# Attention scores rebuilt as two matmuls per head pair over packed high and low operands, with a matching rework of the q and k staging

A Trainium2 kernel in raw Bass, reviewed for correctness before it was run.

## The reference

~~~python
import numpy as np
import jax
import jax.numpy as jnp
def _softmax(x, axis=-1):
    return jax.nn.softmax(x, axis=axis)
def _gelu(x):
    return jax.nn.gelu(x, approximate=True)
def _silu(x):
    return jax.nn.silu(x)
def _sigmoid(x):
    return jax.nn.sigmoid(x)
def _layernorm(x, axis=-1, eps=1e-05):
    m = jnp.mean(x, axis=axis, keepdims=True)
    v = jnp.var(x, axis=axis, keepdims=True)
    return (x - m) / jnp.sqrt(v + eps)
def _scatter_add(tgt, idx, src, axis=0):
    return tgt.at[idx].add(src)
def _segment_sum(src, seg, n):
    return jax.ops.segment_sum(src, seg, n)
kernel_name = 'mk_adj_resnorm_d1_adj_r2_5a28fe'
def setup_inputs(seed: int=0):
    np.random.seed(seed)
    _w = jnp.asarray
    def _rec_inputs():
        import jax
        import jax.numpy as jnp
        _gk = jax.random.key(seed)
        x = 7.22e-05 + 1 * jax.random.normal(jax.random.fold_in(_gk, 1), (128, 128, 512), jnp.float32)
        _a = jax.random.bernoulli(jax.random.fold_in(_gk, 2), 0.125, (128, 128, 128))
        _a = jnp.logical_or(_a, jnp.swapaxes(_a, -1, -2))
        _a = jnp.logical_or(_a, jnp.eye(128, dtype=bool))
        _af = _a.astype(jnp.float32)
        _af = _af * jax.random.uniform(jax.random.fold_in(_gk, 3), (128, 128, 128), jnp.float32, 0.05, 4.42607)
        adj = _af
        return (x, adj)
    x, adj = _rec_inputs()
    def _L0_gnn_setup():
        import jax, jax.numpy as jnp
        import numpy as np
        NUM_HEADS = 16
        key = jax.random.key(seed)
        ks = jax.random.split(key, 7)
        B, N, D = (16, 256, 512)
        return {'x': jax.random.normal(ks[0], (B, N, D), dtype=jnp.float32), 'spatial_encoding': jax.random.normal(ks[1], (B, N, N), dtype=jnp.float32), 'edge_encoding': jax.random.normal(ks[2], (B, N, N), dtype=jnp.float32), 'Wq': jax.random.normal(ks[3], (D, D), dtype=jnp.float32) * D ** (-0.5), 'Wk': jax.random.normal(ks[4], (D, D), dtype=jnp.float32) * D ** (-0.5), 'Wv': jax.random.normal(ks[5], (D, D), dtype=jnp.float32) * D ** (-0.5), 'Wo': jax.random.normal(ks[6], (D, D), dtype=jnp.float32) * D ** (-0.5)}
    _L0_gnn_all = _L0_gnn_setup()
    _L0_gnn_in = {k: v for k, v in _L0_gnn_all.items() if k in ('Wq', 'Wk', 'Wv', 'Wo')}
    del _L0_gnn_all
    return {'x': x, 'adj': adj, 'L0_gnn_Wq': _L0_gnn_in['Wq'], 'L0_gnn_Wk': _L0_gnn_in['Wk'], 'L0_gnn_Wv': _L0_gnn_in['Wv'], 'L0_gnn_Wo': _L0_gnn_in['Wo']}
def reference(x, adj, L0_gnn_Wq, L0_gnn_Wk, L0_gnn_Wv, L0_gnn_Wo):
    import jax
    import jax.numpy as jnp
    def _L0_gnn_ref(x, spatial_encoding, edge_encoding, Wq, Wk, Wv, Wo):
        import jax, jax.numpy as jnp
        import numpy as np
        NUM_HEADS = 16
        B, N, D = x.shape
        H = NUM_HEADS
        hd = D // H
        scale = D ** (-0.5)
        def split_heads(t):
            return t.reshape(B, N, H, hd).transpose(0, 2, 1, 3)
        q = split_heads(x @ Wq.T)
        k = split_heads(x @ Wk.T)
        v = split_heads(x @ Wv.T)
        bias = (spatial_encoding + edge_encoding)[:, None]
        a = jnp.einsum('bhnd,bhmd->bhnm', q, k) * scale + bias
        row_nonzero = jnp.any(a != 0, axis=-1, keepdims=True)
        a = jnp.where(row_nonzero, a, -jnp.inf)
        p = jax.nn.softmax(a, axis=-1)
        p = jnp.where(jnp.isnan(p), 0.0, p)
        o = jnp.einsum('bhnm,bhmd->bhnd', p, v)
        o = o.transpose(0, 2, 1, 3).reshape(B, N, D)
        return o @ Wo.T
    x = _layernorm(x + _L0_gnn_ref(x, adj, adj, L0_gnn_Wq, L0_gnn_Wk, L0_gnn_Wv, L0_gnn_Wo), axis=-1)
    return x
_drawn_inputs = setup_inputs
def setup_inputs(seed=0):
    import zlib
    import numpy as np
    out = dict(_drawn_inputs(seed))
    spreads = {}
    factors = {}
    for name, (base, spread) in spreads.items():
        noise = np.random.default_rng([zlib.crc32(name.encode()), seed]).standard_normal(out[name].shape)
        drawn = base * np.exp(spread * noise) if base else spread * noise
        out[name] = jnp.asarray(drawn.astype(out[name].dtype))
    for name, factor in factors.items():
        out[name] = (out[name] * factor).astype(out[name].dtype)
    return out
~~~

## The kernel before

This version passed the check below.

~~~python
from contextlib import ExitStack
import concourse.bass as bass
from concourse import mybir
F32 = mybir.dt.float32
F32R = mybir.dt.float32r
ALU = mybir.AluOpType
ACT = mybir.ActivationFunctionType
AX = mybir.AxisListType
P = 128
GRAPHS = 128
NODES = 128
D = 512
HEADS = 16
HD = D // HEADS
CH = D // P
TILES = CH
TH = HEADS // TILES
GG = 4
GROUPS = GRAPHS // GG
SPG = TILES * GG
PAIR = 2
STEPS = PAIR * SPG
ITERS = GROUPS // PAIR
SCALE = float(D) ** -0.5
EPS = 1e-5
BIG = 3.0e38
INF = float("inf")
PLAN = [("q", 1, 0), ("v", 0, 1), ("v", 1, 1), ("k", 2, 0),
        ("q", 2, 0), ("o", 0, -1), ("o", 1, -1), ("k", 3, 0),
        ("q", 3, 0), ("o", 2, -1), ("o", 3, -1), ("k", 0, 1),
        ("q", 0, 1), ("v", 2, 1), ("v", 3, 1), ("k", 1, 1)]
FIRST = [("k", 0), ("q", 0), ("v", 0), ("v", 1), ("v", 2), ("v", 3), ("k", 1)]
ORDER = "kqvo"
WEIGHT = {"q": 0, "k": 1, "v": 2, "o": 3}
SPLIT_STEPS = (9, 10, 13, 14)
ADJ_AT = 13
LN_LAG = 6
DRAIN = 10 + LN_LAG + 1
class Step:
    def __init__(self, m, r):
        self.m, self.r = m, r
        self.r16 = r % SPG
        self.par = (r // SPG) % PAIR
        self.t = self.r16 // GG
        self.i = r % GG
    def times(self, per, const):
        return self.m * per + const
    def _count(self, per, const, most):
        n = self.m * per + const
        if isinstance(self.m, int) and not 0 < n <= most:
            return None
        return n
    def quad(self, lag):
        return self._count(STEPS, self.r - lag + 1, GROUPS * SPG)
    def phase(self, lag):
        return self._count(PAIR * TILES, self.r // GG - lag + 1, GROUPS * TILES)
    def group(self, ahead):
        return self._count(PAIR, self.r // SPG + ahead + 1, GROUPS)
    def product(self, lag):
        r = self.r - lag
        kind, index, ahead = PLAN[r % SPG]
        g = r // SPG + ahead
        n = self._count(PAIR * GG, GG * g + index + 1, GRAPHS)
        return None if n is None else (kind, index, g % PAIR, n)
def o_slot(tile, par):
    return tile if tile or not par else TILES
def build(nc, xt_d, x_d, adj_d, wq_d, wk_d, wv_d, wo_d, out_d):
    ctx = ExitStack()
    with ctx:
        def sb(name, shape, dt=F32):
            return ctx.enter_context(nc.sbuf_tensor(name, shape, dt))
        def bank(name):
            return ctx.enter_context(nc.psum_tensor(name, [P, 512], F32))
        def sem(name):
            return ctx.enter_context(nc.semaphore(name))
        w_hi = sb("w_hi", [P, 4, CH, D], F32R)
        w_lo = sb("w_lo", [P, 4, CH, D], F32R)
        xt_raw = sb("xt_raw", [P, 2, 512])
        xt_hi = sb("xt_hi", [P, PAIR, CH, 512], F32R)
        xt_lo = sb("xt_lo", [P, PAIR, CH, 512], F32R)
        q_hi = sb("q_hi", [P, 2, 512], F32R)
        q_lo = sb("q_lo", [P, 2, 512], F32R)
        k_hi = sb("k_hi", [P, 512], F32R)
        k_lo = sb("k_lo", [P, 512], F32R)
        kd_hi = sb("kd_hi", [P, 2, GG, TH * NODES], F32R)
        kd_lo = sb("kd_lo", [P, 2, GG, TH * NODES], F32R)
        v_sb = sb("v_sb", [P, PAIR, GG, D])
        x_sb = sb("x_sb", [P, GG, D])
        adj_sb = sb("adj_sb", [P, PAIR, GG, NODES])
        neg_a = sb("neg_a", [P, 2, TH, NODES])
        e_sb = sb("e_sb", [P, 2, TH, NODES])
        e_t = sb("e_t", [P, 2, TH, NODES])
        o_hi = sb("o_hi", [P, TILES + 1, 512], F32R)
        o_lo = sb("o_lo", [P, TILES + 1, 512], F32R)
        ident = sb("ident", [P, P])
        constants = sb("constants", [P, 5])
        ones, eps, minus_half, one_and_half, minus_one = (constants[:, c:c + 1] for c in range(5))
        neg_max = sb("neg_max", [P, 2, TH])
        neg_min = sb("neg_min", [P, 2, TH])
        sums = sb("sums", [P, 2, TH])
        recip = sb("recip", [P, 2, TH])
        abs_max = sb("abs_max", [P, 2, TH])
        nonzero = sb("nonzero", [P, 2, TH])
        r_inv = sb("r_inv", [P, 2, TH])
        ln_stats = sb("ln_stats", [P, 6])
        mean_var = sb("mean_var", [P, GG, 2])
        ln_tmp = sb("ln_tmp", [P, 7])
        rstd = sb("rstd", [P, GG])
        shift = sb("shift", [P, GG])
        ps_w = [bank("ps_w0"), bank("ps_w1")]
        ps_s = [bank("ps_s0"), bank("ps_s1")]
        ps_t = [bank("ps_t0"), bank("ps_t1")]
        ps_o = [bank("ps_o0"), bank("ps_o1")]
        consts = sem("consts")
        CONSTS = 7
        zeroed = sem("zeroed")
        w_loaded = {(kind, c): sem(f"w{kind}_loaded{c}") for kind in ORDER for c in range(CH)}
        w_hi_done = sem("w_hi_done")
        w_lo_done = sem("w_lo_done")
        xt_staged = {(g, c): sem(f"xt_staged{g}{c}") for g in range(PAIR) for c in range(CH)}
        xt_loaded = [sem(f"xt_loaded{n}") for n in range(2)]
        x_loaded = sem("x_loaded")
        adj_loaded = [sem(f"adj_loaded{n}") for n in range(PAIR)]
        adj_done = sem("adj_done")
        xt_hi_done = sem("xt_hi_done")
        xt_lo_done = sem("xt_lo_done")
        made = {kind: sem(f"{kind}_made") for kind in "qkvo"}
        v_copied = sem("v_copied")
        q_hi_done = sem("q_hi_done")
        q_lo_done = sem("q_lo_done")
        k_hi_done = sem("k_hi_done")
        k_lo_done = sem("k_lo_done")
        kd_done = sem("kd_done")
        scores_done = sem("scores_done")
        biased = sem("biased")
        min_done = sem("min_done")
        exp_done = sem("exp_done")
        turned = sem("turned")
        turned_copied = sem("turned_copied")
        values_done = sem("values_done")
        abs_done = sem("abs_done")
        nonzero_done = sem("nonzero_done")
        recip_done = sem("recip_done")
        r_done = sem("r_done")
        normalised = sem("normalised")
        o_hi_done = sem("o_hi_done")
        o_lo_done = sem("o_lo_done")
        added = sem("added")
        stats_done = sem("stats_done")
        mean_done = sem("mean_done")
        pool_step = sem("pool_step")
        rstd_done = sem("rstd_done")
        normed = sem("normed")
        stored = sem("stored")
        def iterations(eng, step):
            for r in range(STEPS):
                step(Step(0, r))
            with eng.Fori(1, ITERS - 1) as m:
                for r in range(STEPS):
                    step(Step(m, r))
            for r in range(STEPS + DRAIN):
                step(Step(ITERS - 1, r))
        w_stage = {"k": v_sb[:, 1], "q": x_sb[:, :, :], "v": v_sb[:, 0], "o": v_sb[:, 1]}
        xt_stage = {(g, c): buffer[:, c % 2].rearrange("p a b -> p (a b)")
                    for g, c, buffer in ((0, 0, neg_a), (0, 1, neg_a), (0, 2, e_sb), (0, 3, e_sb), (1, 0, e_t), (1, 1, e_t))}
        xt_stage[1, 2] = xt_raw[:, 0, :]
        xt_stage[1, 3] = xt_raw[:, 1, :]
        block = ctx.enter_context(nc.Block())
        @block.sync
        def _(sp):
            def stage_w(kind, c):
                sp.dma_start(w_stage[kind][:, c], {"q": wq_d, "k": wk_d, "v": wv_d, "o": wo_d}[kind][:, c]
                             ).then_inc(w_loaded[kind, c], 16)
            def stage_chunk(g, c):
                sp.dma_start(xt_stage[g, c], xt_d[g, c]).then_inc(xt_staged[g, c], 16)
            for c in range(CH):
                stage_chunk(0, c)
                stage_w("k", c)
            for c in range(CH):
                stage_w("q", c)
            for c in range(CH):
                stage_w("v", c)
            sp.dma_start(adj_sb[:, 0], adj_d[0]).then_inc(adj_loaded[0], 16)
            for c in range(CH):
                stage_chunk(1, c)
            for c in range(CH):
                if c == 0:
                    sp.wait_ge(w_hi_done, CH)
                    sp.wait_ge(w_lo_done, CH)
                stage_w("o", c)
            def step(s):
                g = s.r // SPG
                for c in range(CH):
                    if s.r16 == (0 if c < 2 else SPLIT_STEPS[c - 2] + 2) and (n := s.group(2)) is not None:
                        before = s.times(PAIR * CH, CH * (g + 2) + c - 1)
                        sp.wait_ge(xt_hi_done, before)
                        sp.wait_ge(xt_lo_done, before)
                        sp.dma_start(xt_raw[:, c % 2, :], xt_d[n - 1, c]).then_inc(xt_loaded[c % 2], 16)
                if s.r16 == 0 and (n := s.group(1)) is not None:
                    if (n1 := s.quad(1)) is not None:
                        sp.wait_ge(biased, n1)
                    sp.dma_start(adj_sb[:, 1 - s.par], adj_d[n - 1]).then_inc(adj_loaded[1 - s.par], 16)
                if (p := s.product(LN_LAG)) is not None and p[0] == "o":
                    sp.wait_ge(normed, p[3])
                    sp.dma_start(out_d[s.times(PAIR, (s.r - LN_LAG) // SPG - 1), :, p[1], :],
                                 x_sb[:, p[1], :]).then_inc(stored, 16)
                if s.r16 == 1 and (n := s.group(-1)) is not None:
                    if s.group(-2) is not None:
                        sp.wait_ge(stored, s.times(16 * GG * PAIR, 16 * GG * (g - 1)))
                    sp.dma_start(x_sb[:, :, :], x_d[n - 1]).then_inc(x_loaded, 16)
            sp.wait_ge(w_hi_done, 2 * CH)
            sp.wait_ge(w_lo_done, 2 * CH)
            iterations(sp, step)
            sp.wait_ge(stored, 16 * GRAPHS)
        @block.gpsimd
        def _(pool):
            pool.memset(ident[:, :], 0.0).then_inc(consts, 1)
            pool.memset(ones, 1.0).then_inc(consts, 1)
            pool.memset(eps, EPS).then_inc(consts, 1)
            pool.memset(minus_half, -0.5).then_inc(consts, 1)
            pool.memset(one_and_half, 1.5).then_inc(consts, 1)
            pool.memset(minus_one, -1.0).then_inc(consts, 1)
            pool.memset(kd_hi[:, :, :, :].bitcast(F32), 0.0).then_inc(zeroed, 1)
            pool.wait_ge(consts, 6)
            pool.affine_select(out=ident[:, :], in_=ident[:, :], compare_op=ALU.not_equal, fill=1.0,
                               base=0, pattern=[[-1, P]], channel_multiplier=1).then_inc(consts, 1)
            def spread(slot):
                for dense, diagonal in ((k_hi, kd_hi), (k_lo, kd_lo)):
                    for h in range(TH):
                        rows = slice(HD * h, HD * (h + 1))
                        out = diagonal[rows, slot, :, h * NODES:(h + 1) * NODES]
                        block = dense[rows, :].bitcast(F32).rearrange("p (g n) -> p g n", g=GG)
                        if dense is k_hi and h == 0:
                            pool.tensor_tensor(out, block, constants[rows, 0:1].unsqueeze(2).to_broadcast([HD, GG, NODES]),
                                               ALU.mult)
                        else:
                            last = pool.tensor_scalar(out, block, 1.0, 0.0, ALU.mult, ALU.add)
                last.then_inc(kd_done, 1)
            pool.wait_ge(zeroed, 2)
            pool.wait_ge(consts, CONSTS)
            pool.wait_ge(k_hi_done, 1)
            pool.wait_ge(k_lo_done, 1)
            spread(0)
            def latest(s, kind, lag):
                for more in range(lag, lag + 2 * SPG):
                    if (p := s.product(more)) is not None and p[0] == kind:
                        return p[3]
            def step(s):
                g = s.r // SPG
                def min_count(const):
                    n = s.times(PAIR * CH, const)
                    return min(n, CH * GROUPS) if isinstance(n, int) else n
                if s.r16 - 1 in SPLIT_STEPS and s.group(2) is not None:
                    c = SPLIT_STEPS.index(s.r16 - 1)
                    n = s.times(PAIR * CH, CH * (g + 2) + c + 1)
                    pool.wait_ge(kd_done, latest(s, "k", 2))
                    pool.wait_ge(xt_hi_done, n)
                    pool.tensor_tensor(xt_lo[:, s.par, c, :], xt_raw[:, c % 2, :],
                                       xt_hi[:, s.par, c, :].bitcast(F32), ALU.subtract).then_inc(xt_lo_done, 1)
                if (p := s.product(1)) is not None and p[0] == "k":
                    pool.wait_ge(k_hi_done, p[3])
                    pool.wait_ge(k_lo_done, p[3])
                    if (n1 := s.quad(1)) is not None:
                        pool.wait_ge(scores_done, n1)
                    pool.wait_ge(xt_lo_done, min_count(CH * (g + 2) + sum(step + 1 <= s.r16 for step in SPLIT_STEPS)))
                    if (n1 := latest(s, "o", 4)) is not None:
                        pool.wait_ge(rstd_done, n1)
                    spread(p[1] % 2)
                if (p := s.product(3)) is not None and p[0] == "o":
                    i = p[1]
                    ve, minus_mean, y, vy, vyy, half, rest = (ln_tmp[:, c:c + 1] for c in range(7))
                    before = GG * ((s.r - 3) // SPG - 1) + i
                    def own(c):
                        pool.wait_ge(pool_step, s.times(8 * PAIR * GG, 8 * before + c))
                    pool.wait_ge(kd_done, latest(s, "k", 1))
                    if not (isinstance(p[3], int) and p[3] == 1):
                        pool.wait_ge(rstd_done, p[3] - 1)
                    pool.wait_ge(mean_done, p[3])
                    pool.tensor_tensor(ve, mean_var[:, i, 1:2], eps, ALU.add).then_inc(pool_step, 1)
                    pool.tensor_tensor(minus_mean, mean_var[:, i, 0:1], minus_one, ALU.mult).then_inc(pool_step, 1)
                    own(1)
                    pool.tensor_tensor(y, ve, minus_half, ALU.pow).then_inc(pool_step, 1)
                    own(3)
                    pool.tensor_tensor(vy, ve, y, ALU.mult).then_inc(pool_step, 1)
                    own(4)
                    pool.tensor_tensor(vyy, vy, y, ALU.mult).then_inc(pool_step, 1)
                    own(5)
                    pool.tensor_tensor(half, vyy, minus_half, ALU.mult).then_inc(pool_step, 1)
                    own(6)
                    pool.tensor_tensor(rest, half, one_and_half, ALU.add).then_inc(pool_step, 1)
                    own(7)
                    pool.tensor_tensor(rstd[:, i:i + 1], y, rest, ALU.mult).then_inc(pool_step, 1)
                    own(8)
                    pool.tensor_tensor(shift[:, i:i + 1], minus_mean, rstd[:, i:i + 1], ALU.mult).then_inc(rstd_done, 1)
            iterations(pool, step)
        @block.tensor
        def _(pe):
            def split_product(out, chunks, lhs_hi, lhs_lo, rhs_hi, rhs_lo, before=None):
                for c in range(chunks):
                    if before:
                        before(c)
                    pe.matmul(out, lhs_lo(c), rhs_hi(c), start=(c == 0), stop=False)
                    pe.matmul(out, lhs_hi(c), rhs_lo(c), start=False, stop=False)
                for c in range(chunks):
                    last = pe.matmul(out, lhs_hi(c), rhs_hi(c), start=False, stop=(c == chunks - 1))
                return last
            def weight_product(kind, index, par, out, before=None):
                w, cols = WEIGHT[kind], slice(index * P, (index + 1) * P)
                if kind in "qk":
                    last = split_product(out, CH, lambda c: w_hi[:, w, c, cols], lambda c: w_lo[:, w, c, cols],
                                         lambda c: xt_hi[:, par, c, :], lambda c: xt_lo[:, par, c, :], before)
                elif kind == "v":
                    last = split_product(out, CH, lambda c: xt_hi[:, par, c, cols], lambda c: xt_lo[:, par, c, cols],
                                         lambda c: w_hi[:, w, c, :], lambda c: w_lo[:, w, c, :], before)
                else:
                    last = split_product(out, CH, lambda c: o_hi[:, o_slot(c, par), cols],
                                         lambda c: o_lo[:, o_slot(c, par), cols],
                                         lambda c: w_hi[:, w, c, :], lambda c: w_lo[:, w, c, :], before)
                last.then_inc(made[kind], 1)
            released = {"v": v_copied, "k": k_lo_done, "q": q_lo_done, "o": added}
            for u, (kind, index) in enumerate(FIRST):
                def before(c):
                    n = CH * ORDER.index(kind) + c + 1
                    if kind == "k":
                        pe.wait_ge(xt_hi_done, c + 1)
                        pe.wait_ge(xt_lo_done, c + 1)
                    pe.wait_ge(w_hi_done, n)
                    pe.wait_ge(w_lo_done, n)
                if u >= 2:
                    k2, i2 = FIRST[u - 2]
                    pe.wait_ge(released[k2], i2 + 1)
                weight_product(kind, index, 0, ps_w[(u + 1) % 2][:, :], before if index == 0 else None)
            pe.wait_ge(consts, CONSTS)
            def step(s):
                b = s.r % 2
                if s.quad(0) is not None:
                    if s.i == 0:
                        pe.wait_ge(kd_done, s.phase(0))
                        pe.wait_ge(q_lo_done, s.phase(0))
                    if (n := s.quad(2)) is not None:
                        pe.wait_ge(biased, n)
                    slot, nodes = s.t % 2, slice(s.i * NODES, (s.i + 1) * NODES)
                    split_product(ps_s[b][:, :], 1, lambda c: q_hi[:, slot, nodes], lambda c: q_lo[:, slot, nodes],
                                  lambda c: kd_hi[:, slot, s.i, :], lambda c: kd_lo[:, slot, s.i, :]
                                  ).then_inc(scores_done, 1)
                if (n := s.quad(2)) is not None:
                    if (n4 := s.quad(4)) is not None:
                        pe.wait_ge(turned_copied, n4)
                    pe.wait_ge(normalised, n)
                    for h in range(TH):
                        last = pe.transpose(ps_t[b][:, h * P:(h + 1) * P], e_sb[:, b, h, :], ident[:, :])
                    last.then_inc(turned, 1)
                if (p := s.product(0)) is not None:
                    kind, index, par, n = p
                    for lag in range(2, SPG, 2):
                        if (p2 := s.product(lag)) is not None:
                            pe.wait_ge(released[p2[0]], p2[3])
                            break
                    if kind == "v" and index == 0:
                        pe.wait_ge(xt_hi_done, s.times(PAIR * CH, CH * (s.r // SPG + 2)))
                        pe.wait_ge(xt_lo_done, s.times(PAIR * CH, CH * (s.r // SPG + 2)))
                    if kind == "o" and index == 0:
                        if not isinstance(s.m, int) or s.m == 0:
                            pe.wait_ge(w_hi_done, 4 * CH)
                            pe.wait_ge(w_lo_done, 4 * CH)
                        pe.wait_ge(o_hi_done, s.times(PAIR * TILES, TILES * (s.r // SPG)))
                        pe.wait_ge(o_lo_done, s.times(PAIR * TILES, TILES * (s.r // SPG)))
                    weight_product(kind, index, par, ps_w[b][:, :])
                if (n := s.quad(2)) is not None:
                    r2 = s.r - 2
                    par, t, i = (r2 // SPG) % PAIR, (r2 % SPG) // GG, r2 % GG
                    if r2 % SPG < GG:
                        pe.wait_ge(v_copied, s.times(PAIR * GG, GG * (r2 // SPG) + i + 1))
                    if i == 0 and (n1 := s.phase(2)) is not None:
                        pe.wait_ge(o_lo_done, n1)
                    pe.wait_ge(turned_copied, n)
                    for h in range(TH):
                        cols = slice((TH * t + h) * HD, (TH * t + h + 1) * HD)
                        last = pe.matmul(ps_o[(r2 // GG) % 2][HD * h:HD * (h + 1), i * P:(i + 1) * P], v_sb[:, par, i, cols],
                                         e_t[:, b, h, :], start=True, stop=True)
                    last.then_inc(values_done, 1)
            iterations(pe, step)
        @block.scalar
        def _(act):
            def copy(out, in_, scale=1.0):
                return act.activation(out, in_, ACT.Copy, scale=scale)
            def take(kind, index, par, n, in_, later):
                act.wait_ge(made[kind], n)
                if kind == "v":
                    copy(v_sb[:, par, index, :], in_).then_inc(v_copied, 1)
                elif kind == "q":
                    copy(q_hi[:, index % 2, :], in_, SCALE).then_inc(q_hi_done, 1)
                elif kind == "k":
                    if later:
                        act.wait_ge(kd_done, n - 1)
                    copy(k_hi[:, :], in_).then_inc(k_hi_done, 1)
            def weight_hi(kind, c):
                act.wait_ge(w_loaded[kind, c], 16)
                copy(w_hi[:, WEIGHT[kind], c, :], w_stage[kind][:, c]).then_inc(w_hi_done, 1)
            def staged_hi(g, c):
                act.wait_ge(xt_staged[g, c], 16)
                copy(xt_hi[:, g, c, :], xt_stage[g, c]).then_inc(xt_hi_done, 1)
            def first(u):
                kind, index = FIRST[u]
                take(kind, index, 0, index + 1, ps_w[(u + 1) % 2][:, :], False)
            for c in range(CH):
                staged_hi(0, c)
                weight_hi("k", c)
            for c in range(CH):
                weight_hi("q", c)
            first(0)
            for c in range(CH):
                weight_hi("v", c)
            first(1)
            first(2)
            for c in range(CH):
                staged_hi(1, c)
            first(3)
            for c in range(CH):
                weight_hi("o", c)
            first(4)
            first(5)
            def step(s):
                b = s.r % 2
                if (p := s.product(1)) is not None and p[0] != "o":
                    kind, index, par, n = p
                    if isinstance(s.m, int) and s.m == 0 and (kind, par, index) == ("v", 1, 0):
                        act.wait_ge(w_lo_done, 4 * CH)
                    take(kind, index, par, n, ps_w[1 - b][:, :], True)
                if (n := s.quad(2)) is not None:
                    if (n4 := s.quad(4)) is not None:
                        act.wait_ge(values_done, n4)
                    act.wait_ge(turned, n)
                    copy(e_t[:, b].rearrange("p a b -> p (a b)"), ps_t[b][:, :]).then_inc(turned_copied, 1)
                if (n := s.quad(0)) is not None:
                    if (n2 := s.quad(2)) is not None:
                        act.wait_ge(turned, n2)
                    act.wait_ge(biased, n)
                    for h in range(TH):
                        last = act.activation(e_sb[:, b, h, :], neg_a[:, b, h, :], ACT.Exp, scale=-1.0,
                                              bias=neg_max[:, b, h:h + 1],
                                              accum_out=sums[:, b, h:h + 1])
                    last.then_inc(exp_done, 1)
                if s.r16 in SPLIT_STEPS and s.group(2) is not None:
                    c = SPLIT_STEPS.index(s.r16)
                    g = s.r // SPG
                    if c == 0:
                        act.wait_ge(made["q"], s.times(PAIR * TILES, TILES * (g + 1)))
                    act.wait_ge(xt_loaded[c % 2], s.times(16 * PAIR * 2, 16 * (2 * g + c // 2 + 1)))
                    copy(xt_hi[:, s.par, c, :], xt_raw[:, c % 2, :]).then_inc(xt_hi_done, 1)
                if s.i == 2 and (n := s.phase(1)) is not None:
                    f = s.r // GG - 1
                    g, t = f // TILES, f % TILES
                    free = s._count(PAIR * GG, GG * (g if t else g - 1), GRAPHS)
                    if free is not None:
                        act.wait_ge(made["o"], free)
                    act.wait_ge(values_done, s.quad(3))
                    copy(o_hi[:, o_slot(t, g % PAIR), :], ps_o[f % 2][:, :]).then_inc(o_hi_done, 1)
                if (p := s.product(LN_LAG)) is not None and p[0] == "o":
                    act.wait_ge(rstd_done, p[3])
                    row = x_sb[:, p[1], :]
                    act.activation(row, row, ACT.Identity, scale=rstd[:, p[1]:p[1] + 1],
                                   bias=shift[:, p[1]:p[1] + 1]).then_inc(normed, 1)
            iterations(act, step)
        @block.vector
        def _(dve):
            def rest(out, whole, hi):
                return dve.tensor_tensor(out, whole, hi.bitcast(F32), ALU.subtract)
            def x_lo(par, c, n, whole):
                dve.wait_ge(xt_hi_done, n)
                rest(xt_lo[:, par, c, :], whole, xt_hi[:, par, c, :]).then_inc(xt_lo_done, 1)
            def double_adj(par):
                adj = adj_sb[:, par].rearrange("p a b -> p (a b)")
                dve.tensor_scalar(adj, adj, 2.0, None, ALU.mult).then_inc(adj_done, 1)
            def take_lo(kind, index, n, in_, later):
                if kind == "q":
                    dve.wait_ge(q_hi_done, n)
                    dve.scalar_tensor_tensor(out=q_lo[:, index % 2, :], in0=in_, scalar=SCALE,
                                             in1=q_hi[:, index % 2, :].bitcast(F32), op0=ALU.mult,
                                             op1=ALU.subtract).then_inc(q_lo_done, 1)
                elif kind == "k":
                    if later:
                        dve.wait_ge(kd_done, n - 1)
                    dve.wait_ge(k_hi_done, n)
                    rest(k_lo[:, :], in_, k_hi[:, :]).then_inc(k_lo_done, 1)
            def weight_lo(kind, c):
                dve.wait_ge(w_hi_done, CH * ORDER.index(kind) + c + 1)
                w = WEIGHT[kind]
                rest(w_lo[:, w, c, :], w_stage[kind][:, c], w_hi[:, w, c, :]).then_inc(w_lo_done, 1)
            dve.memset(kd_lo[:, :, :, :].bitcast(F32), 0.0).then_inc(zeroed, 1)
            for c in range(CH):
                x_lo(0, c, c + 1, xt_stage[0, c])
                weight_lo("k", c)
            for c in range(CH):
                weight_lo("q", c)
            take_lo("k", 0, 1, ps_w[1][:, :], False)
            for c in range(CH):
                weight_lo("v", c)
            take_lo("q", 0, 1, ps_w[0][:, :], False)
            for c in range(CH):
                x_lo(1, c, CH + c + 1, xt_stage[1, c])
            for c in range(CH):
                weight_lo("o", c)
            dve.wait_ge(adj_loaded[0], 16)
            double_adj(0)
            def step(s):
                b = s.r % 2
                g = s.r // SPG
                if s.i == 3 and (n := s.phase(1)) is not None:
                    f = s.r // GG - 1
                    slot = o_slot(f % TILES, (f // TILES) % PAIR)
                    dve.wait_ge(o_hi_done, n)
                    rest(o_lo[:, slot, :], ps_o[f % 2][:, :], o_hi[:, slot, :]).then_inc(o_lo_done, 1)
                if (n := s.quad(0)) is not None:
                    dve.wait_ge(scores_done, n)
                    if s.r16 == 0:
                        dve.wait_ge(adj_done, s.group(0))
                    if (n2 := s.quad(2)) is not None:
                        dve.wait_ge(exp_done, n2)
                aggr = (p := s.product(3)) is not None and p[0] == "o"
                if aggr:
                    dve.wait_ge(stats_done, p[3])
                a = 1 - b
                def bias(h):
                    return dve.tensor_tensor_reduce(
                        out=neg_a[:, b, h, :], in0=ps_s[b][:, h * NODES:(h + 1) * NODES],
                        in1=adj_sb[:, s.par, s.i, :], scale=-1.0, scalar=INF, op0=ALU.add, op1=ALU.min,
                        accum_out=neg_max[:, b, h:h + 1])
                if (n := s.quad(1)) is not None:
                    n3 = s.quad(3)
                    if n3 is not None:
                        dve.wait_ge(abs_done, n3)
                    dve.wait_ge(biased, n)
                    dve.tensor_reduce(neg_min[:, a], neg_a[:, a], AX.X, ALU.max).then_inc(min_done, 1)
                    if n3 is not None:
                        dve.wait_ge(r_done, n3)
                    dve.wait_ge(exp_done, n)
                    dve.reciprocal(recip[:, a], sums[:, a]).then_inc(recip_done, 1)
                if s.quad(0) is not None:
                    bias(0)
                if aggr:
                    dve.bn_aggr(mean_var[:, p[1], :], ln_stats[:, :]).then_inc(mean_done, 1)
                if (n := s.quad(1)) is not None:
                    if n3 is not None:
                        dve.wait_ge(nonzero_done, n3)
                    dve.wait_ge(min_done, n)
                    dve.scalar_tensor_tensor(out=abs_max[:, a], in0=neg_max[:, a], scalar=-1.0, in1=neg_min[:, a],
                                             op0=ALU.mult, op1=ALU.max).then_inc(abs_done, 1)
                if s.quad(0) is not None:
                    bias(1)
                if (n := s.quad(1)) is not None:
                    dve.wait_ge(abs_done, n)
                    dve.tensor_scalar(nonzero[:, a], abs_max[:, a], 0.0, None, ALU.is_gt).then_inc(nonzero_done, 1)
                if s.quad(0) is not None:
                    bias(2)
                if (n := s.quad(1)) is not None:
                    if n3 is not None:
                        dve.wait_ge(normalised, n3)
                    dve.wait_ge(nonzero_done, n)
                    dve.wait_ge(recip_done, n)
                    dve.scalar_tensor_tensor(out=r_inv[:, a], in0=recip[:, a], scalar=0.0, in1=nonzero[:, a],
                                             op0=ALU.max, op1=ALU.mult).then_inc(r_done, 1)
                if s.quad(0) is not None:
                    bias(3).then_inc(biased, 1)
                if (n := s.quad(1)) is not None:
                    dve.wait_ge(r_done, n)
                    dve.scalar_tensor_tensor(out=e_sb[:, a], in0=e_sb[:, a], scalar=BIG,
                                             in1=r_inv[:, a].unsqueeze(2).to_broadcast([P, TH, NODES]),
                                             op0=ALU.min, op1=ALU.mult).then_inc(normalised, 1)
                if (p := s.product(1)) is not None:
                    kind, index, par, n = p
                    if kind == "o":
                        if index == 0:
                            dve.wait_ge(x_loaded, s.times(16 * PAIR, 16 * ((s.r - 1) // SPG)))
                        dve.wait_ge(made["o"], n)
                        row = x_sb[:, index, :]
                        dve.tensor_tensor(row, ps_w[1 - b][:, :], row, ALU.add).then_inc(added, 1)
                    else:
                        take_lo(kind, index, n, ps_w[1 - b][:, :], True)
                if (p := s.product(2)) is not None and p[0] == "o":
                    n = p[3]
                    dve.wait_ge(added, n)
                    if not (isinstance(n, int) and n == 1):
                        dve.wait_ge(mean_done, n - 1)
                    dve.bn_stats(ln_stats[:, :], x_sb[:, p[1], :]).then_inc(stats_done, 1)
                if s.r16 == ADJ_AT and s.group(1) is not None:
                    dve.wait_ge(adj_loaded[1 - s.par], s.times(16, 16 * (s.par + 1)))
                    double_adj(1 - s.par)
            iterations(dve, step)
def kernel(x, adj, L0_gnn_Wq, L0_gnn_Wk, L0_gnn_Wv, L0_gnn_Wo):
    import numpy as np
    import concourse.bacc as bacc
    from concourse.bass_utils import run_bass_kernel_spmd
    x, adj = np.asarray(x), np.asarray(adj)
    def turned(w):
        return np.ascontiguousarray(np.asarray(w).T.reshape(CH, P, D).transpose(1, 0, 2))
    xg = x.reshape(GROUPS, GG, NODES, D)
    arrays = {
        "xt": np.ascontiguousarray(xg.reshape(GROUPS, GG * NODES, CH, P).transpose(0, 2, 3, 1)),
        "x": np.ascontiguousarray(xg.transpose(0, 2, 1, 3)),
        "adj": np.ascontiguousarray(adj.reshape(GROUPS, GG, NODES, NODES).transpose(0, 2, 1, 3)),
        "wq": turned(L0_gnn_Wq),
        "wk": turned(L0_gnn_Wk),
        "wv": turned(L0_gnn_Wv),
        "wo": turned(L0_gnn_Wo),
    }
    nc = bacc.Bacc("TRN2", target_bir_lowering=False, num_devices=1)
    aps = [nc.dram_tensor(name, a.shape, F32, kind="ExternalInput").ap() for name, a in arrays.items()]
    out = nc.dram_tensor("out", [GROUPS, NODES, GG, D], F32, kind="ExternalOutput").ap()
    build(nc, *aps, out)
    r = run_bass_kernel_spmd(nc, [arrays], core_ids=[0])
    got = r.results[0]["out"]
    return np.ascontiguousarray(got.transpose(0, 2, 1, 3)).reshape(GRAPHS, NODES, D)
~~~

## The change

The score product kept q and k as high and low float32r parts and ran three matmuls of width 512 against two block-diagonal k buffers. The new version works on pairs of heads. The 64 rows a pair leaves idle carry the cross term, so one matmul of `q_mix` against `k_mix` gives low-high plus high-low, and a second of zero-padded `q_hi` against the same `k_mix` adds high-high. GpSimd places the moved blocks, signalled by `k_mixed` and `q_mixed`. The aim is less TensorE work and less SBUF at the same precision.

~~~diff
--- before.py
+++ after.py
@@ -14,8 +14,10 @@
 HD = D // HEADS
 CH = D // P
 TILES = CH
 TH = HEADS // TILES
+PAIRS = TH // 2
+HALF = P // 2
 GG = 4
 GROUPS = GRAPHS // GG
 SPG = TILES * GG
 PAIR = 2
@@ -77,14 +79,13 @@
         w_lo = sb("w_lo", [P, 4, CH, D], F32R)
         xt_raw = sb("xt_raw", [P, 2, 512])
         xt_hi = sb("xt_hi", [P, PAIR, CH, 512], F32R)
         xt_lo = sb("xt_lo", [P, PAIR, CH, 512], F32R)
-        q_hi = sb("q_hi", [P, 2, 512], F32R)
-        q_lo = sb("q_lo", [P, 2, 512], F32R)
+        q_hi = sb("q_hi", [P, 2, PAIRS, 512], F32R)
+        q_mix = sb("q_mix", [P, 2, PAIRS, 512], F32R)
         k_hi = sb("k_hi", [P, 512], F32R)
         k_lo = sb("k_lo", [P, 512], F32R)
-        kd_hi = sb("kd_hi", [P, 2, GG, TH * NODES], F32R)
-        kd_lo = sb("kd_lo", [P, 2, GG, TH * NODES], F32R)
+        k_mix = sb("k_mix", [P, 2, GG, PAIRS, 2 * NODES], F32R)
         v_sb = sb("v_sb", [P, PAIR, GG, D])
         x_sb = sb("x_sb", [P, GG, D])
         adj_sb = sb("adj_sb", [P, PAIR, GG, NODES])
         neg_a = sb("neg_a", [P, 2, TH, NODES])
@@ -129,9 +130,10 @@
         q_hi_done = sem("q_hi_done")
         q_lo_done = sem("q_lo_done")
         k_hi_done = sem("k_hi_done")
         k_lo_done = sem("k_lo_done")
-        kd_done = sem("kd_done")
+        k_mixed = sem("k_mixed")
+        q_mixed = sem("q_mixed")
         scores_done = sem("scores_done")
         biased = sem("biased")
         min_done = sem("min_done")
         exp_done = sem("exp_done")
@@ -219,61 +221,90 @@
             pool.memset(eps, EPS).then_inc(consts, 1)
             pool.memset(minus_half, -0.5).then_inc(consts, 1)
             pool.memset(one_and_half, 1.5).then_inc(consts, 1)
             pool.memset(minus_one, -1.0).then_inc(consts, 1)
-            pool.memset(kd_hi[:, :, :, :].bitcast(F32), 0.0).then_inc(zeroed, 1)
+            pool.memset(q_hi[:, :, :, :].bitcast(F32), 0.0).then_inc(zeroed, 1)
+            pool.memset(k_mix[:, 0].bitcast(F32), 0.0).then_inc(zeroed, 1)
             pool.wait_ge(consts, 6)
             pool.affine_select(out=ident[:, :], in_=ident[:, :], compare_op=ALU.not_equal, fill=1.0,
                                base=0, pattern=[[-1, P]], channel_multiplier=1).then_inc(consts, 1)
-            def spread(slot):
-                for dense, diagonal in ((k_hi, kd_hi), (k_lo, kd_lo)):
-                    for h in range(TH):
-                        rows = slice(HD * h, HD * (h + 1))
-                        out = diagonal[rows, slot, :, h * NODES:(h + 1) * NODES]
-                        block = dense[rows, :].bitcast(F32).rearrange("p (g n) -> p g n", g=GG)
-                        if dense is k_hi and h == 0:
-                            pool.tensor_tensor(out, block, constants[rows, 0:1].unsqueeze(2).to_broadcast([HD, GG, NODES]),
-                                               ALU.mult)
-                        else:
-                            last = pool.tensor_scalar(out, block, 1.0, 0.0, ALU.mult, ALU.add)
-                last.then_inc(kd_done, 1)
-            pool.wait_ge(zeroed, 2)
+            def place(parts):
+                for n, (out, in_) in enumerate(parts):
+                    in_ = in_.bitcast(F32).rearrange("p (g n) -> p g n", g=GG)
+                    if n == 0:
+                        one = constants[0:HD, 0:1]
+                        pool.tensor_tensor(out, in_, one.unsqueeze(2).to_broadcast([HD, GG, NODES]), ALU.mult)
+                    else:
+                        last = pool.tensor_scalar(out, in_, 1.0, 0.0, ALU.mult, ALU.add)
+                return last
+            def mix_k(slot):
+                parts = []
+                for p in range(PAIRS):
+                    for j in range(2):
+                        home = HALF * p + HD * j
+                        away = HALF * (1 - p) + HD * j
+                        cols = slice(j * NODES, (j + 1) * NODES)
+                        parts.append((k_mix[home:home + HD, slot, :, p, cols], k_hi[home:home + HD, :]))
+                        parts.append((k_mix[away:away + HD, slot, :, p, cols], k_lo[home:home + HD, :]))
+                place(parts).then_inc(k_mixed, 1)
+            def mix_q(slot):
+                parts = []
+                for p in range(PAIRS):
+                    for j in range(2):
+                        home = HALF * p + HD * j
+                        away = HALF * (1 - p) + HD * j
+                        parts.append((q_mix[away:away + HD, slot, p, :].rearrange("p (g n) -> p g n", g=GG),
+                                      q_hi[home:home + HD, slot, p, :]))
+                place(parts).then_inc(q_mixed, 1)
+            pool.wait_ge(zeroed, 3)
             pool.wait_ge(consts, CONSTS)
             pool.wait_ge(k_hi_done, 1)
             pool.wait_ge(k_lo_done, 1)
-            spread(0)
+            mix_k(0)
+            pool.wait_ge(q_hi_done, 1)
+            mix_q(0)
             def latest(s, kind, lag):
                 for more in range(lag, lag + 2 * SPG):
                     if (p := s.product(more)) is not None and p[0] == kind:
                         return p[3]
             def step(s):
                 g = s.r // SPG
+                def parts_placed(lag):
+                    pool.wait_ge(k_mixed, latest(s, "k", lag))
+                    pool.wait_ge(q_mixed, latest(s, "q", lag))
+                def wide_done():
+                    split = sum(step + 1 <= s.r16 for step in SPLIT_STEPS)
+                    pool.wait_ge(xt_lo_done, min_count(CH * (g + 2) + split))
+                    if (n1 := latest(s, "o", 4)) is not None:
+                        pool.wait_ge(rstd_done, n1)
                 def min_count(const):
                     n = s.times(PAIR * CH, const)
                     return min(n, CH * GROUPS) if isinstance(n, int) else n
                 if s.r16 - 1 in SPLIT_STEPS and s.group(2) is not None:
                     c = SPLIT_STEPS.index(s.r16 - 1)
                     n = s.times(PAIR * CH, CH * (g + 2) + c + 1)
-                    pool.wait_ge(kd_done, latest(s, "k", 2))
+                    parts_placed(2)
                     pool.wait_ge(xt_hi_done, n)
                     pool.tensor_tensor(xt_lo[:, s.par, c, :], xt_raw[:, c % 2, :],
                                        xt_hi[:, s.par, c, :].bitcast(F32), ALU.subtract).then_inc(xt_lo_done, 1)
                 if (p := s.product(1)) is not None and p[0] == "k":
                     pool.wait_ge(k_hi_done, p[3])
                     pool.wait_ge(k_lo_done, p[3])
                     if (n1 := s.quad(1)) is not None:
                         pool.wait_ge(scores_done, n1)
-                    pool.wait_ge(xt_lo_done, min_count(CH * (g + 2) + sum(step + 1 <= s.r16 for step in SPLIT_STEPS)))
-                    if (n1 := latest(s, "o", 4)) is not None:
-                        pool.wait_ge(rstd_done, n1)
-                    spread(p[1] % 2)
+                    wide_done()
+                    mix_k(p[1] % 2)
+                if (p := s.product(1)) is not None and p[0] == "q":
+                    pool.wait_ge(q_hi_done, p[3])
+                    wide_done()
+                    mix_q(p[1] % 2)
                 if (p := s.product(3)) is not None and p[0] == "o":
                     i = p[1]
                     ve, minus_mean, y, vy, vyy, half, rest = (ln_tmp[:, c:c + 1] for c in range(7))
                     before = GG * ((s.r - 3) // SPG - 1) + i
                     def own(c):
                         pool.wait_ge(pool_step, s.times(8 * PAIR * GG, 8 * before + c))
-                    pool.wait_ge(kd_done, latest(s, "k", 1))
+                    parts_placed(1)
                     if not (isinstance(p[3], int) and p[3] == 1):
                         pool.wait_ge(rstd_done, p[3] - 1)
                     pool.wait_ge(mean_done, p[3])
                     pool.tensor_tensor(ve, mean_var[:, i, 1:2], eps, ALU.add).then_inc(pool_step, 1)
@@ -334,16 +365,20 @@
             def step(s):
                 b = s.r % 2
                 if s.quad(0) is not None:
                     if s.i == 0:
-                        pe.wait_ge(kd_done, s.phase(0))
+                        pe.wait_ge(k_mixed, s.phase(0))
+                        pe.wait_ge(q_mixed, s.phase(0))
                         pe.wait_ge(q_lo_done, s.phase(0))
                     if (n := s.quad(2)) is not None:
                         pe.wait_ge(biased, n)
                     slot, nodes = s.t % 2, slice(s.i * NODES, (s.i + 1) * NODES)
-                    split_product(ps_s[b][:, :], 1, lambda c: q_hi[:, slot, nodes], lambda c: q_lo[:, slot, nodes],
-                                  lambda c: kd_hi[:, slot, s.i, :], lambda c: kd_lo[:, slot, s.i, :]
-                                  ).then_inc(scores_done, 1)
+                    for p in range(PAIRS):
+                        out = ps_s[b][:, p * 2 * NODES:(p + 1) * 2 * NODES]
+                        pe.matmul(out, q_mix[:, slot, p, nodes], k_mix[:, slot, s.i, p, :], start=True, stop=False)
+                        last = pe.matmul(out, q_hi[:, slot, p, nodes], k_mix[:, slot, s.i, p, :], start=False,
+                                         stop=True)
+                    last.then_inc(scores_done, 1)
                 if (n := s.quad(2)) is not None:
                     if (n4 := s.quad(4)) is not None:
                         pe.wait_ge(turned_copied, n4)
                     pe.wait_ge(normalised, n)
@@ -388,12 +423,15 @@
                 act.wait_ge(made[kind], n)
                 if kind == "v":
                     copy(v_sb[:, par, index, :], in_).then_inc(v_copied, 1)
                 elif kind == "q":
-                    copy(q_hi[:, index % 2, :], in_, SCALE).then_inc(q_hi_done, 1)
+                    for p in range(PAIRS):
+                        rows = slice(HALF * p, HALF * (p + 1))
+                        last = copy(q_hi[rows, index % 2, p, :], in_[rows, :], SCALE)
+                    last.then_inc(q_hi_done, 1)
                 elif kind == "k":
                     if later:
-                        act.wait_ge(kd_done, n - 1)
+                        act.wait_ge(k_mixed, n - 1)
                     copy(k_hi[:, :], in_).then_inc(k_hi_done, 1)
             def weight_hi(kind, c):
                 act.wait_ge(w_loaded[kind, c], 16)
                 copy(w_hi[:, WEIGHT[kind], c, :], w_stage[kind][:, c]).then_inc(w_hi_done, 1)
@@ -410,8 +448,9 @@
                 weight_hi("q", c)
             first(0)
             for c in range(CH):
                 weight_hi("v", c)
+            act.wait_ge(zeroed, 3)
             first(1)
             first(2)
             for c in range(CH):
                 staged_hi(1, c)
@@ -474,21 +513,24 @@
                 dve.tensor_scalar(adj, adj, 2.0, None, ALU.mult).then_inc(adj_done, 1)
             def take_lo(kind, index, n, in_, later):
                 if kind == "q":
                     dve.wait_ge(q_hi_done, n)
-                    dve.scalar_tensor_tensor(out=q_lo[:, index % 2, :], in0=in_, scalar=SCALE,
-                                             in1=q_hi[:, index % 2, :].bitcast(F32), op0=ALU.mult,
-                                             op1=ALU.subtract).then_inc(q_lo_done, 1)
+                    for p in range(PAIRS):
+                        rows = slice(HALF * p, HALF * (p + 1))
+                        last = dve.scalar_tensor_tensor(out=q_mix[rows, index % 2, p, :], in0=in_[rows, :],
+                                                        scalar=SCALE, in1=q_hi[rows, index % 2, p, :].bitcast(F32),
+                                                        op0=ALU.mult, op1=ALU.subtract)
+                    last.then_inc(q_lo_done, 1)
                 elif kind == "k":
                     if later:
-                        dve.wait_ge(kd_done, n - 1)
+                        dve.wait_ge(k_mixed, n - 1)
                     dve.wait_ge(k_hi_done, n)
                     rest(k_lo[:, :], in_, k_hi[:, :]).then_inc(k_lo_done, 1)
             def weight_lo(kind, c):
                 dve.wait_ge(w_hi_done, CH * ORDER.index(kind) + c + 1)
                 w = WEIGHT[kind]
                 rest(w_lo[:, w, c, :], w_stage[kind][:, c], w_hi[:, w, c, :]).then_inc(w_lo_done, 1)
-            dve.memset(kd_lo[:, :, :, :].bitcast(F32), 0.0).then_inc(zeroed, 1)
+            dve.memset(k_mix[:, 1].bitcast(F32), 0.0).then_inc(zeroed, 1)
             for c in range(CH):
                 x_lo(0, c, c + 1, xt_stage[0, c])
                 weight_lo("k", c)
             for c in range(CH):
~~~

## The check

The check is the build for the chip, then a run in the instruction-level simulator with its race detector on. The run must end, and the outputs must be finite and agree with the reference within bounds. The ways it can end:

A. it passes
B. a data race: two accesses to the same memory (SBUF, PSUM or DRAM) that nothing orders, a PSUM bank conflict among them
C. a semaphore race: a wait that different increments can meet, or an increment or clear that is not ordered with a wait and can change what the wait sees
D. deadlock or hang: instructions wait on each other for ever, whether the build finds the cycle, the simulator stops, or the run times out
E. NaN or inf turns up in an output or on the way
F. wrong values: finite, but they differ from the reference by more than the check allows
G. a read of memory that was never written or still holds another tile's data, or an access out of bounds
H. the build refuses the kernel: no space, an operand or instruction that the hardware rules do not allow, or a check of the builder such as low-precision accumulation
I. the chip stops the program with an error

## The review, before the run

**Algebra and layout.** For pair p, head j, the home rows start at 64p+32j = 32h. `k_mix` holds k_hi at home and k_lo at away (64(1-p)+32j), both in column block j. `q_mix` holds q_lo at home, from the vector engine, and q_hi at away, from `mix_q`. The first matmul gives q_lo·k_hi + q_hi·k_lo. The second gives q_hi·k_hi, because the away rows of `q_hi` stay zero. Output column 256p+128j equals h*NODES, which is what `bias(h)` reads. The terms match the old ones.

**Uninitialised reads.** `q_hi` is zeroed whole. `k_mix[:, 0]` and `k_mix[:, 1]` are zeroed by Pool and the vector engine. `q_mix` needs no memset, since its two 64-row halves are both written. `zeroed` totals 3. Pool waits for 3 before placing, and ScalarE waits for 3 before `first(1)`, its first q write.

**PSUM.** Both pairs share bank `ps_s[b]`. Pair 1's `start=True` clears the bank's written bits, as the Trainium skill's "PSUM — Partial Sum Buffer" page says, but pair 0's group has already ended and its data stays. Reuse still waits on `biased`.

**`k_mix` reuse.** k products at plan steps 3, 7, 11, 15 are placed at steps 4, 8, 12, 16. Pool first waits `scores_done >= s.quad(1)`. At step 4 that is 4, so phase 0 has finished with slot 0. `k_hi` and `k_lo` are rewritten only after `k_mixed >= n-1`.

**`q_hi` and `q_mix` reuse.**
- q products run at steps 0, 4, 8, 12. In each, PE issues that step's scores before the product, and the slot's last reader was the step before.
- So `made["q"]` implies the old reads are over. ScalarE waits on it, and Pool and the vector engine wait on `q_hi_done`.
- The earlier `mix_q` read of `q_hi` is covered: PE passed `q_mixed >= s.phase(0)` on that slot before issuing the product. At step 8, q3 rewrites slot 1; PE passed `q_mixed >= 2` at step 4.
- The vector engine and Pool write disjoint rows of `q_mix`. PE waits on `q_lo_done` and `q_mixed`.

**Counts.** Initial placement gives k_mixed = q_mixed = 1. Step 0 places k1 (PLAN[15], group 0, n=2) and step 1 places q1 (n=2), both before phase 1 at step 4. Later q values are 4g+2, 4g+3, 4g+4, 4g+5, in order. `parts_placed(2)` runs before the step's placement and `parts_placed(1)` after it, matching what Pool has issued. In the drain, products beyond 128 become None, and `latest` still finds 128 within its 32-step search. `wide_done` at q steps 1, 5, 9, 13 asks for 0, 0, 0, 2 splits, all issued earlier by Pool; `min_count` caps at 128.

**Deadlock.** Phase 3 at step 12 needs q3, placed at Pool step 9 ahead of that step's layer-norm part. Pool's step-8 layer-norm part needs only PE step 8, which needs q2 from Pool step 5. No cycle. The start-up order also closes, as the memsets depend on nobody.

**Split q evacuation.** ScalarE and the vector engine take two 64-row halves and signal on the second. The vector engine starts after `q_hi_done`, so the two do not meet in the `ps_w` bank.

**Space.** `kd_hi` and `kd_lo` free 32 KiB per partition. `k_mix` takes 16, and the q buffers grow by 8. The total falls from about 204.5 to 196.5 KiB.

**Least trusted place.** `place` makes GpSimd read one quadrant and write another, for example rows 0–31 to 64–95; the old code never shifted partitions. Blocks are 32 rows at multiples of 32, and the two inputs of the leading `tensor_tensor` both start at partition 0. No placement reads what another placement wrote. One increment on the last instruction was already the pattern in `spread`. A refusal or ordering complaint here is the remaining risk.

A 86%, B 4%, C 1%, D 2%, E 1%, F 2%, G 1%, H 3%, I 0%

Forecast: A

## The result

The version passed the check.

## An earlier try

An earlier version of this change failed with a data race:

~~~text
PsumBankConflict: PSUM bank conflict (core 0): PE WRITE(ps_s0) and the earlier PE WRITE(ps_s0) both use PSUM bank 2, partitions 0-31, and nothing orders them: the earlier instruction is PE instruction #86 and engine PE is only synchronized with PE instructions through #60. PSUM collision: two Tensor Engine matmuls from different row tiles (stationary operands at SBUF partitions 0 and 64, tiling mode 64x128) write the same PSUM bank quadrant (partitions 0-127 and 0-127) without ordering. The PE array runs different row tiles of one tiling mode concurrently; on trn2 this is NRT error 1004 (PSUM_COLLISION) at 4 or more fp32 columns per matmul and silently wrong sums at 1-2 columns. Order the two with a semaphore wait, or put them on different banks. (neuron-cc's scheduler fences such pairs, in a pass concourse does not run; Tile serializes the accesses to each PSUM bank.)
Prior Instruction I-1655 :  PE Matmult out=[dt.float32@ps_s0_set:[[512, 128], [1, 256]]] in=[dt.float32r@k_mix_set:[[4096, 64], [1, 256]], dt.float32r@q_hi_set:[[1024, 64], [1, 128]]] start_tensor_calc=False stop_tensor_calc=True tile_size=(64, 128) tile_position=(0, 0) 
[cut]
~~~

From that version to this one:

~~~diff
--- before.py
+++ after.py
@@ -80,7 +80,7 @@
         xt_raw = sb("xt_raw", [P, 2, 512])
         xt_hi = sb("xt_hi", [P, PAIR, CH, 512], F32R)
         xt_lo = sb("xt_lo", [P, PAIR, CH, 512], F32R)
-        q_hi = sb("q_hi", [P, 2, 512], F32R)
+        q_hi = sb("q_hi", [P, 2, PAIRS, 512], F32R)
         q_mix = sb("q_mix", [P, 2, PAIRS, 512], F32R)
         k_hi = sb("k_hi", [P, 512], F32R)
         k_lo = sb("k_lo", [P, 512], F32R)
@@ -222,6 +222,7 @@
             pool.memset(minus_half, -0.5).then_inc(consts, 1)
             pool.memset(one_and_half, 1.5).then_inc(consts, 1)
             pool.memset(minus_one, -1.0).then_inc(consts, 1)
+            pool.memset(q_hi[:, :, :, :].bitcast(F32), 0.0).then_inc(zeroed, 1)
             pool.memset(k_mix[:, 0].bitcast(F32), 0.0).then_inc(zeroed, 1)
             pool.wait_ge(consts, 6)
             pool.affine_select(out=ident[:, :], in_=ident[:, :], compare_op=ALU.not_equal, fill=1.0,
@@ -252,9 +253,9 @@
                         home = HALF * p + HD * j
                         away = HALF * (1 - p) + HD * j
                         parts.append((q_mix[away:away + HD, slot, p, :].rearrange("p (g n) -> p g n", g=GG),
-                                      q_hi[home:home + HD, slot, :]))
+                                      q_hi[home:home + HD, slot, p, :]))
                 place(parts).then_inc(q_mixed, 1)
-            pool.wait_ge(zeroed, 2)
+            pool.wait_ge(zeroed, 3)
             pool.wait_ge(consts, CONSTS)
             pool.wait_ge(k_hi_done, 1)
             pool.wait_ge(k_lo_done, 1)
@@ -372,10 +373,9 @@
                         pe.wait_ge(biased, n)
                     slot, nodes = s.t % 2, slice(s.i * NODES, (s.i + 1) * NODES)
                     for p in range(PAIRS):
-                        rows = slice(HALF * p, HALF * (p + 1))
                         out = ps_s[b][:, p * 2 * NODES:(p + 1) * 2 * NODES]
                         pe.matmul(out, q_mix[:, slot, p, nodes], k_mix[:, slot, s.i, p, :], start=True, stop=False)
-                        last = pe.matmul(out, q_hi[rows, slot, nodes], k_mix[rows, slot, s.i, p, :], start=False,
+                        last = pe.matmul(out, q_hi[:, slot, p, nodes], k_mix[:, slot, s.i, p, :], start=False,
                                          stop=True)
                     last.then_inc(scores_done, 1)
                 if (n := s.quad(2)) is not None:
@@ -424,7 +424,10 @@
                 if kind == "v":
                     copy(v_sb[:, par, index, :], in_).then_inc(v_copied, 1)
                 elif kind == "q":
-                    copy(q_hi[:, index % 2, :], in_, SCALE).then_inc(q_hi_done, 1)
+                    for p in range(PAIRS):
+                        rows = slice(HALF * p, HALF * (p + 1))
+                        last = copy(q_hi[rows, index % 2, p, :], in_[rows, :], SCALE)
+                    last.then_inc(q_hi_done, 1)
                 elif kind == "k":
                     if later:
                         act.wait_ge(k_mixed, n - 1)
@@ -446,6 +449,7 @@
             first(0)
             for c in range(CH):
                 weight_hi("v", c)
+            act.wait_ge(zeroed, 3)
             first(1)
             first(2)
             for c in range(CH):
@@ -513,7 +517,7 @@
                     for p in range(PAIRS):
                         rows = slice(HALF * p, HALF * (p + 1))
                         last = dve.scalar_tensor_tensor(out=q_mix[rows, index % 2, p, :], in0=in_[rows, :],
-                                                        scalar=SCALE, in1=q_hi[rows, index % 2, :].bitcast(F32),
+                                                        scalar=SCALE, in1=q_hi[rows, index % 2, p, :].bitcast(F32),
                                                         op0=ALU.mult, op1=ALU.subtract)
                     last.then_inc(q_lo_done, 1)
                 elif kind == "k":
~~~

## Why

**Two pairs in one score bank.** This is where the earlier try failed. It fed the second matmul with `q_hi[rows, slot, nodes]` and `k_mix[rows, slot, s.i, p, :]`, 64 rows at a time, where `rows` is `slice(HALF * p, HALF * (p + 1))`. The tool names stationary operands at SBUF partitions 0 and 64 in tiling mode 64x128, both writing `ps_s0` with nothing to order them. The printed prior instruction reads `q_hi` and `k_mix` over 64 partitions at `tile_position=(0, 0)`. The later one is cut, but its partition 64 start fits the same line for p = 1. The two outputs were disjoint column ranges, and that did not help.

In the passing version all four score matmuls of a step take 128 rows: `pe.matmul(out, q_hi[:, slot, p, nodes], k_mix[:, slot, s.i, p, :], start=False,`. No two row tiles remain to run at once. Separate banks were not free: the pairs `ps_w`, `ps_s`, `ps_t` and `ps_o` already hold all eight.

**The idle half must be zero.** A full-height second matmul also meets the pair's k_lo, which `mix_k` places in the away rows of its `k_mix` plane. It adds nothing there only because `q_hi` has a plane per pair and the lines `pool.memset(q_hi[:, :, :, :].bitcast(F32), 0.0)` and `copy(q_hi[rows, index % 2, p, :], in_[rows, :], SCALE)` leave the away rows at zero for good. Without the memset those rows would hold the simulator's NaN fill. Not run.

**Memset against first copy.** ScalarE first writes `q_hi` in `first(1)`. The PE work it waits for there does not depend on Pool, so `act.wait_ge(zeroed, 3)` is what puts the memset first. Three increments feed it: two from Pool and one from the vector engine. A threshold left at 2 could be met before one of the three regions was cleared. Not run.

**Order of the four matmuls.** As the Trainium skill's page "PSUM — Partial Sum Buffer" explains, a start flag clears the written bits of the whole bank in the quadrants it touches, without clearing data. Pair 0 finishes both matmuls before pair 1 starts. Issuing both `q_mix` matmuls first would make pair 0's second one overwrite its cross terms. Not run.

**Reuse of `q_hi` and `q_mix`.** q products run at steps 0, 4, 8 and 12. At step 8, q3 refills slot 1, whose last score reads were issued at step 7 and earlier in PE order. ScalarE waits on `made["q"]`, and Pool and the vector engine wait on `q_hi_done` behind it. The older reads of `q_hi` by Pool and the vector engine ended before step 4, where PE passed `pe.wait_ge(q_mixed, s.phase(0))` and `pe.wait_ge(q_lo_done, s.phase(0))`. Dropping the `q_mixed` wait would leave PE's reads of the away rows unordered with Pool's writes of them. Not run.

**Reuse of `k_mix`.** `mix_k` follows `pool.wait_ge(scores_done, n1)`. For the placement at step 4 that count is 4, all of phase 0, the last reader of slot 0.

**Not settled.** The message printed from the earlier run names one conflict and says nothing about the other waits in that version. The step from it to the pass changed operands, memset and waits together; only the row-tile cause is tied to tool text. No run removes one wait alone.

## On a chip

The pass leaves open whether GpSimd elementwise instructions can move 32-row blocks between quadrants, as `mix_q` does from rows 0–31 to rows 64–95. The Trainium skill's page "GPSIMD Engine Reference" has each core work on its own 16 partitions for ordinary elementwise work and does not describe an output on other partitions; no chip run is shown.

## The review in hindsight

The forecast was right. What carried it was the slot and count work: the q products at steps 0, 4, 8 and 12, the reading "at step 8, q3 rewrites slot 1; PE passed `q_mixed >= 2` at step 4", and the three `zeroed` increments with ScalarE's wait before `first(1)`.

There is one real gap. The PSUM paragraph says "Both pairs share bank `ps_s[b]`" and then treats only the written bits and the reuse through `biased`. It never asks how many rows each matmul contracts over, though that decides whether PE may run two of them at once into one bank. The passing code answers it: every operand is sliced `[:, slot, ...]`, so all are 128 rows high. With the 64-row slices of the earlier try, the same paragraph would have read just as safe. The note that "the away rows of `q_hi` stay zero" was used for the algebra only, while the padding is also what keeps the matmuls at full height.

The place named as least trusted, GpSimd moving blocks between quadrants, drew no complaint from the build or the simulator.

## What to carry to other kernels

When a change splits one matmul into several that share a PSUM bank, check the row count and start partition of every stationary operand: two row tiles of one tiling mode writing one bank quadrant with nothing to order them conflict even on disjoint columns. Padding the idle rows with zeros to full height is one way out; check that the zeros are written before first use, ordered against the first real write and not overwritten later, and that the moving operand's rows they meet hold written, finite values. Finish each accumulation group before another group's start flag touches the same bank quadrant.
